# Ordering of the attention head-sum stores on the sync queue, and the tensor engine's wait on drained accumulators before its input transposes

A Trainium2 kernel in raw Bass, reviewed for correctness before it was run.

## The reference

~~~python
import numpy as np
import jax
import jax.numpy as jnp
def _softmax(x, axis=-1):
    return jax.nn.softmax(x, axis=axis)
def _gelu(x):
    return jax.nn.gelu(x, approximate=True)
def _silu(x):
    return jax.nn.silu(x)
def _sigmoid(x):
    return jax.nn.sigmoid(x)
def _layernorm(x, axis=-1, eps=1e-05):
    m = jnp.mean(x, axis=axis, keepdims=True)
    v = jnp.var(x, axis=axis, keepdims=True)
    return (x - m) / jnp.sqrt(v + eps)
def _scatter_add(tgt, idx, src, axis=0):
    return tgt.at[idx].add(src)
def _segment_sum(src, seg, n):
    return jax.ops.segment_sum(src, seg, n)
kernel_name = 'mk_cond_seq_d1_seqx_r2_a3c5b6'
def setup_inputs(seed: int=0):
    np.random.seed(seed)
    _w = jnp.asarray
    def _rec_inputs():
        import jax
        import jax.numpy as jnp
        _rk = jax.random.key(seed)
        x = -0.0003482 + 1 * jax.random.normal(jax.random.fold_in(_rk, 1), (2, 2048, 576), jnp.float32)
        _lenS = 2048 - jax.random.randint(jax.random.fold_in(_rk, 7), (2,), 0, max(1, 2048 // 4) + 1, jnp.int32)
        _lenS2 = 2048 - jax.random.randint(jax.random.fold_in(_rk, 8), (2,), 0, max(1, 2048 // 4) + 1, jnp.int32)
        cond_1152 = 0.00257642 + 1.0011 * jax.random.normal(jax.random.fold_in(_rk, 11), (2, 576), jnp.float32)
        return (x, cond_1152)
    x, cond_1152 = _rec_inputs()
    def _L0_cond_setup():
        import jax, jax.numpy as jnp
        import numpy as np
        H = 576
        NH = 16
        HD = H // NH
        MLP = int(H * 4.0)
        EPS = 1e-06
        def _ln(z, scale=None):
            m = jnp.mean(z, axis=-1, keepdims=True)
            v = jnp.mean(jnp.square(z - m), axis=-1, keepdims=True)
            y = (z - m) * jax.lax.rsqrt(v + EPS)
            if scale is not None:
                y = y * scale
            return y
        key = jax.random.key(seed)
        ks = jax.random.split(key, 16)
        B, N = (16, 512)
        x = jax.random.normal(ks[0], (B, N, H), dtype=jnp.float32)
        c = jax.random.normal(ks[1], (B, H), dtype=jnp.float32)
        def xav(k, fan_in, fan_out):
            lim = np.sqrt(6.0 / (fan_in + fan_out))
            return jax.random.uniform(k, (fan_in, fan_out), jnp.float32, -lim, lim)
        w_mod = 0.02 * jax.random.normal(ks[2], (H, 6 * H), dtype=jnp.float32)
        b_mod = 0.02 * jax.random.normal(ks[3], (6 * H,), dtype=jnp.float32)
        w_qkv = xav(ks[4], H, 3 * H)
        b_qkv = jnp.zeros((3 * H,), jnp.float32)
        g_q = jnp.ones((HD,), jnp.float32)
        g_k = jnp.ones((HD,), jnp.float32)
        w_proj = xav(ks[5], H, H)
        b_proj = jnp.zeros((H,), jnp.float32)
        w1 = xav(ks[6], H, MLP)
        b1 = jnp.zeros((MLP,), jnp.float32)
        w2 = xav(ks[7], MLP, H)
        b2 = jnp.zeros((H,), jnp.float32)
        return dict(x=x, c=c, w_mod=w_mod, b_mod=b_mod, w_qkv=w_qkv, b_qkv=b_qkv, g_q=g_q, g_k=g_k, w_proj=w_proj, b_proj=b_proj, w1=w1, b1=b1, w2=w2, b2=b2)
    _L0_cond_all = _L0_cond_setup()
    _L0_cond_in = {k: v for k, v in _L0_cond_all.items() if k in ('w_mod', 'b_mod', 'w_qkv', 'b_qkv', 'g_q', 'g_k', 'w_proj', 'b_proj', 'w1', 'b1', 'w2', 'b2')}
    del _L0_cond_all
    return {'x': x, 'cond_1152': cond_1152, 'L0_cond_w_mod': _L0_cond_in['w_mod'], 'L0_cond_b_mod': _L0_cond_in['b_mod'], 'L0_cond_w_qkv': _L0_cond_in['w_qkv'], 'L0_cond_b_qkv': _L0_cond_in['b_qkv'], 'L0_cond_g_q': _L0_cond_in['g_q'], 'L0_cond_g_k': _L0_cond_in['g_k'], 'L0_cond_w_proj': _L0_cond_in['w_proj'], 'L0_cond_b_proj': _L0_cond_in['b_proj'], 'L0_cond_w1': _L0_cond_in['w1'], 'L0_cond_b1': _L0_cond_in['b1'], 'L0_cond_w2': _L0_cond_in['w2'], 'L0_cond_b2': _L0_cond_in['b2']}
def reference(x, cond_1152, L0_cond_w_mod, L0_cond_b_mod, L0_cond_w_qkv, L0_cond_b_qkv, L0_cond_g_q, L0_cond_g_k, L0_cond_w_proj, L0_cond_b_proj, L0_cond_w1, L0_cond_b1, L0_cond_w2, L0_cond_b2):
    import jax
    import jax.numpy as jnp
    def _L0_cond_ref(x, c, w_mod, b_mod, w_qkv, b_qkv, g_q, g_k, w_proj, b_proj, w1, b1, w2, b2):
        import jax, jax.numpy as jnp
        import numpy as np
        H = 576
        NH = 16
        HD = H // NH
        MLP = int(H * 4.0)
        EPS = 1e-06
        def _ln(z, scale=None):
            m = jnp.mean(z, axis=-1, keepdims=True)
            v = jnp.mean(jnp.square(z - m), axis=-1, keepdims=True)
            y = (z - m) * jax.lax.rsqrt(v + EPS)
            if scale is not None:
                y = y * scale
            return y
        B, N, _ = x.shape
        mod = jax.nn.swish(c) @ w_mod + b_mod
        sh_msa, sc_msa, g_msa, sh_mlp, sc_mlp, g_mlp = jnp.split(mod, 6, axis=1)
        xn = _ln(x) * (1 + sc_msa[:, None, :]) + sh_msa[:, None, :]
        qkv = xn @ w_qkv + b_qkv
        qkv = qkv.reshape(B, N, 3, NH, HD).transpose(2, 0, 3, 1, 4)
        q, k, v = (qkv[0], qkv[1], qkv[2])
        q = _ln(q, g_q)
        k = _ln(k, g_k)
        attn = jax.nn.softmax(jnp.einsum('bhqd,bhkd->bhqk', q, k) * HD ** (-0.5), axis=-1)
        o = jnp.einsum('bhqk,bhkd->bhqd', attn, v)
        o = o.transpose(0, 2, 1, 3).reshape(B, N, H) @ w_proj + b_proj
        x = x + g_msa[:, None, :] * o
        xn2 = _ln(x) * (1 + sc_mlp[:, None, :]) + sh_mlp[:, None, :]
        h = jax.nn.gelu(xn2 @ w1 + b1, approximate=True)
        x = x + g_mlp[:, None, :] * (h @ w2 + b2)
        return x
    x = _L0_cond_ref(x, cond_1152, L0_cond_w_mod, L0_cond_b_mod, L0_cond_w_qkv, L0_cond_b_qkv, L0_cond_g_q, L0_cond_g_k, L0_cond_w_proj, L0_cond_b_proj, L0_cond_w1, L0_cond_b1, L0_cond_w2, L0_cond_b2)
    return x
_drawn_inputs = setup_inputs
def setup_inputs(seed=0):
    import zlib
    import numpy as np
    out = dict(_drawn_inputs(seed))
    spreads = {'L0_cond_b_qkv': (0.0, 0.33),
     'L0_cond_g_q': (1.0, 0.6),
     'L0_cond_g_k': (1.0, 0.6),
     'L0_cond_b_proj': (0.0, 0.289),
     'L0_cond_b1': (0.0, 0.361),
     'L0_cond_b2': (0.0, 0.329)}
    factors = {'L0_cond_b_mod': 4.309}
    for name, (base, spread) in spreads.items():
        noise = np.random.default_rng([zlib.crc32(name.encode()), seed]).standard_normal(out[name].shape)
        drawn = base * np.exp(spread * noise) if base else spread * noise
        out[name] = jnp.asarray(drawn.astype(out[name].dtype))
    for name, factor in factors.items():
        out[name] = (out[name] * factor).astype(out[name].dtype)
    return out
~~~

## The kernel before

This version failed with a semaphore race:

~~~text
SemaphoreRace: Activation (I-9055) waits for semaphore $160 at_oT_stored >= 144, which can be met by SP (I-402) (incremented it to 112), SP (I-407) (incremented it to 128), SP (I-416) (incremented it to 144) and also by SP (I-428) (incremented it to 160), SP (I-433) (incremented it to 176), SP (I-440) (incremented it to 192): on hardware the wait may pass after either.
~~~

Parts that the change does not touch are left out, as marked.

~~~python
import concourse.bass as bass
import numpy as np
from concourse import mybir
from contextlib import ExitStack
F32 = mybir.dt.float32
F32R = mybir.dt.float32r
F16 = mybir.dt.float16
BF16 = mybir.dt.bfloat16
I32 = mybir.dt.int32
ALU = mybir.AluOpType
ACT = mybir.ActivationFunctionType
AX = mybir.AxisListType
B, N, H = 2, 2048, 576
NH = 16
HD = H // NH
MLP = 4 * H
EPS = 1e-6
P = 128
KF = H // P
KT = H - KF * P
KC = KF + 1
CH = 512
TPC = CH // P
NCH = N // CH
NT = N // P
GH = 4
NG = NH // GH
GW = GH * HD
QK = 2 * GH
VW = 2 * HD + 1
VP = VW + 1
RW = HD + 1
RP = RW + 1
SW = 3 * HD + 1
SP = 112
FT = MLP // P
HALF = H // 2
WS = 64.0
STEPS = NT // 2
UNITS = GH * NCH
LAG = 3
NP = 4
SAFE = 64.0
OT = 2
OS = 3 * 16
# ... lines 46 to 50 left out
class Cut:
    def __init__(self, w, bias, out, cols, thirds=False):
        self.w, self.bias, self.out, self.cols, self.thirds = w, bias, out, cols, thirds
    def part(self, p0, p1, slot, c0):
        row = self.out[p0:p1, slot, :]
        if self.thirds:
            return row.rearrange("p (g t j) -> p g t j", g=NG, t=3)[:, :, c0 // H, :]
        return row[:, c0:c0 + H].rearrange("p (g j) -> p g j", g=NG)
    def grouped(self, ap):
        return ap.rearrange("p (g j) -> p g j", g=NG)
class Cutter:
    PIECE = KC * H
    STAGE = PIECE + 2 * H
    def __init__(self, nc, ctx, tag, stage, mats, w2=None, w2s=None):
        sem = lambda n: ctx.enter_context(nc.semaphore(tag + n))
# ... lines 66 to 143 left out
def modulation(nc, keep, c, w_mod, b_mod, g_q, g_k, b2, gates_dram, w_qkv):
    with ExitStack() as ctx:
        sb = lambda n, s, d: ctx.enter_context(nc.sbuf_tensor(n, s, d))
        sem = lambda n: ctx.enter_context(nc.semaphore(n))
# ... lines 148 to 158 left out
        pcol = ctx.enter_context(nc.psum_tensor("pcol", [P, 512], F32))
        prow = ctx.enter_context(nc.psum_tensor("prow", [P, 4, 512], F32))
# ... lines 161 to 167 left out
        VECS = (0, 1, 3, 4, 2, 5)
# ... lines 169 to 256 left out
                for half in range(2):
                    for k in range(KC):
                        kr = P if k < KF else KT
                        last = nc.tensor.matmul(pair(n)[:, half, :], sT[0:kr, k, :],
                                                wm[0:kr, k, vec * H + half * HALF:vec * H + (half + 1) * HALF],
                                                start=(k == 0), stop=(k == KC - 1))
                last.then_inc(rows_ready, 1)
            pe.wait_ge(ident_done, 1)
            pe.wait_ge(turn_ready, 4)
            for n in range(4):
                for k in range(KC):
                    last = nc.tensor.transpose(pcol[:, (n * KC + k) * B:(n * KC + k + 1) * B], rows[:, n, k * P:(k + 1) * P], keep.ident[0:B, 0:B])
            last.then_inc(cols_ready, 1)
def split_products(xhi, xlo, w, tokens, cols, bias=True):
    for k in range(KF):
        yield xhi[:, k, tokens], w[:, k, cols]
        yield xhi[:, k, tokens], w[:, KF + k, cols]
        yield xlo[:, k, tokens], w[:, k, cols]
    yield xhi[:, KF, tokens], w[:, 8, cols]
    if bias:
        yield xlo[0:97, KF, tokens], w[0:97, 9, cols]
    else:
        yield xlo[0:KT, KF, tokens], w[0:KT, 8, cols]
def attention(nc, keep, x, sums_dram, den_dram, wq):
    with ExitStack() as ctx:
        sb = lambda n, s, d: ctx.enter_context(nc.sbuf_tensor("at_" + n, s, d))
        sem = lambda n: ctx.enter_context(nc.semaphore("at_" + n))
        xf = x.rearrange("b n h -> (b n) h")
        mv = sb("mv", [P, TPC, 2], F32)
        rstd = sb("rstd", [P, 2, TPC], F32)
        xhi = sb("xhi", [P, KC, N], F16)
        xlo = sb("xlo", [P, KC, N], F16)
        total = sb("total", [P, TPC * QK], F32)
        ssq = sb("ssq", [P, 2, 2, TPC * QK], F32)
        stats = ssq[:, :, :, :].rearrange("p a b n -> p (a b n)")[:, 0:TPC * 2 * 6].rearrange("p (i h n) -> p i h n", h=2, n=6)
        qkT = sb("qkT", [SP, 2 * QK, N], F16)
        v32 = sb("v32", [P, 2 * NT, GH, HD], F32)
        v16 = sb("v16", [P, 2, NT, VP], F16)
        vr = sb("vr", [P, 2, NT, RP], F32R)
        traw = sb("traw", [P, QK, HD], F32)
        txc = sb("txc", [P, QK, HD], F32)
        ttotal = sb("ttotal", [P, QK], F32)
        diag = txc[:, :, :].rearrange("p e d -> p (e d)").bitcast(F16)[:, 0:P]
        tssq = sb("tssq", [P, 2, QK], F32)
        tstk = sb("tstk", [P, QK, SP], F16)
        oT = sb("oT", [VW, 2, CH], F32)
        pgate = keep.gate[:, 15:19]
        nmax = mv[:, 0, :]
        def overlaid(*sets):
            size = lambda tensors: sum(-(-int(np.prod(shape[1:])) * (2 if d == F16 else 4) // 32) * 32 for _, shape, d in tensors)
            pad = max(map(size, sets)) - size(sets[-1])
            if pad:
                sets = (*sets[:-1], [*sets[-1], (sets[-1][0][0] + "_pad", [P, pad // 4], F32)])
            made = []
            for n, tensors in enumerate(sets):
                with ExitStack() as one:
                    place = ctx if n == len(sets) - 1 else one
                    made += [place.enter_context(nc.sbuf_tensor("at_" + name, shape, d)) for name, shape, d in tensors]
            return made
        xin, y, aff, stk, raw, xc, p, plo, *_ = overlaid(
            [("xin", [P, 2 * TPC, H], F32),
             ("y", [P, TPC, KC * P], F32),
             ("aff", [P, 2, CH], F32)],
            [("stk", [P, 2, TPC, QK, SP], F16),
             ("raw", [P, TPC, 3 * GW], F32), ("xc", [P, 2, TPC, QK, HD], F32)],
            [("p", [P, NP, 2 * CH], F32),
             ("plo", [P, NP, 2 * CH], F32R)])
        sq = raw[:, :, 0:2 * GW]
        ps = ctx.enter_context(nc.psum_tensor("at_ps", [P, 8, 512], F32))
        mm_bank = lambda i: ps[:, i, :]
        tq_bank = lambda i: ps[:, 4 + i, :].bitcast(F16)
        acc = ps[:, 4:6, :].rearrange("p a n -> p (a n)")
        tile_bank = ps[:, 7, :]
        x_loaded = sem("x_loaded")
        stats_ready, mv_ready, var_ready, rstd_ready, y_ready = sem("stats"), sem("mv"), sem("var"), sem("rstd"), sem("y")
        xt_ready, aff_ready, xhi_ready, xlo_ready = sem("xt"), sem("aff"), sem("xhi"), sem("xlo")
        qkv_ready, raw_ready = sem("qkv"), sem("raw")
        v_ready, total_ready, xc_ready, sq_ready, ssq_ready, msq_ready, hrstd_ready = (
            sem("v"), sem("total"), sem("xc"), sem("sq"), sem("ssq"), sem("msq"), sem("hrstd"))
        yn_ready, yg_ready, high_ready, low_ready = sem("yn"), sem("yg"), sem("high"), sem("low")
        tq_ready, tq_act, tq_dve, fixed = sem("tq"), sem("tq_act"), sem("tq_dve"), sem("fixed")
        scores_ready, exp_done, plo_ready, pv_done = sem("scores"), sem("exp"), sem("plo"), sem("pv")
        oT_ready, oT_stored = sem("oT"), sem("oT_stored")
        t_mm, t_raw, t_total, t_xc, t_sq, t_ssq, t_msq, t_rstd, t_yn, t_yg, t_high, t_low, t_tq, t_evac = (
            sem("t_" + n) for n in ("mm", "raw", "total", "xc", "sq", "ssq", "msq", "rstd", "yn", "yg", "high", "low", "tq", "evac"))
        vh_ready, head_ready = sem("vh"), sem("head")
        g_scores, g_max, g_diag, g_row, g_done = sem("g_scores"), sem("g_max"), sem("g_diag"), sem("g_row"), sem("g_done")
        block = ctx.enter_context(nc.Block())
        @block.sync
        def _(sp):
            with sp.Fori(0, B) as b:
                with sp.Fori(0, NCH) as j:
                    J = b * NCH + j
                    sp.wait_ge(y_ready, J + 1)
                    sp.wait_ge(x_loaded, 16 * J + 16)
                    sp.dma_start(xin[:, bass.ds((j % 2) * TPC, TPC), :],
                                 xf[bass.ds(b * N + j * CH, CH), :].rearrange("(i p) n -> p i n", p=P)).then_inc(x_loaded, 16)
                with sp.Fori(0, NH) as h:
                    for qc in range(NCH):
                        C = b * NCH + qc
                        sp.wait_ge(oT_ready, (b * NH + h) * NCH + qc + 1 + OT)
                        for part, row in ((0, 0), (1, RW)):
                            sp.dma_start(sums_dram[part, bass.ds(C, 1), bass.ds(h * HD, HD), :].rearrange("c d t -> (c d) t"),
                                         oT[row:row + HD, qc % 2, :]).then_inc(oT_stored, 16)
                        sp.dma_start(den_dram[bass.ds(C, 1), bass.ds(h, 1), :].rearrange("c h t -> (c h) t"),
                                     oT[HD:RW, qc % 2, :]).then_inc(oT_stored, 16)
            sp.wait_ge(oT_stored, OS * (B * NG * UNITS + OT))
        @block.gpsimd
        def _(pool):
            def head(it, part, h, done):
                v = v32[:, bass.ds(part * NT, NT), h, :]
                gate = lambda n: pool.tensor_tensor(pgate[:, n:n + 1], keep.eps[:, 0:1], keep.eps[:, 0:1], ALU.add)
                pool.wait_ge(pv_done, done * STEPS + 1)
                gate(0)
                pool.tensor_copy(vr[:, h % 2, :, 0:HD], v)
                pool.tensor_copy(v16[:, h % 2, :, 0:HD], v).then_inc(vh_ready, 1)
                pool.wait_ge(vh_ready, it * GH + h + 1)
                gate(1)
                pool.tensor_tensor(v16[:, h % 2, :, RW:VW], v, v16[:, h % 2, :, 0:HD], ALU.subtract).then_inc(head_ready, 1)
            with pool.Fori(0, B) as b:
                with pool.Fori(0, NCH) as j:
                    J = b * NCH + j
                    pool.wait_ge(mv_ready, J + 1)
                    pool.tensor_tensor(rstd[:, 0, :], mv[:, :, 1], keep.eps[:, 0:TPC], ALU.add).then_inc(var_ready, 1)
                    pool.wait_ge(var_ready, J + 1)
                    pool.tensor_tensor(rstd[:, 1, :], rstd[:, 0, :], keep.power[:, 0:TPC], ALU.pow).then_inc(rstd_ready, 1)
                for j in range(NCH):
                    C = b * NCH + j
                    pool.wait_ge(ssq_ready, C + 2)
                    pool.tensor_tensor(ssq[:, j % 2, 1, :], ssq[:, j % 2, 0, :], keep.head_eps[:, :], ALU.add).then_inc(msq_ready, 1)
                    pool.wait_ge(msq_ready, C + 1)
                    pool.tensor_tensor(ssq[:, j % 2, 1, :], ssq[:, j % 2, 1, :], keep.power[:, 0:TPC * QK], ALU.pow).then_inc(hrstd_ready, 1)
                pool.wait_ge(v_ready, (b + 1) * NCH)
                pool.tensor_tensor(pgate[:, 2:3], keep.eps[:, 0:1], keep.eps[:, 0:1], ALU.add)
                head(b * NG, 0, 0, b * NG * UNITS)
                with pool.Fori(0, NG - 1) as g:
                    it = b * NG + g
                    for h in range(GH):
                        for qc in range(NCH):
                            X = (b * (NG - 1) + g) * NT + h * NCH + qc
                            pool.wait_ge(t_ssq, X + 2)
                            pool.tensor_tensor(tssq[:, 1, :], tssq[:, 0, :], keep.head_eps[:, 0:QK], ALU.add).then_inc(t_msq, 1)
                            pool.wait_ge(t_msq, X + 1)
                            pool.tensor_tensor(tssq[:, 1, :], tssq[:, 1, :], keep.power[:, 0:QK], ALU.pow).then_inc(t_rstd, 1)
                            if qc == 2 and h + 1 < GH:
                                head(it, g % 2, h + 1, it * UNITS + h * NCH)
                    pool.wait_ge(t_raw, (b * (NG - 1) + g + 1) * NT)
                    pool.tensor_tensor(pgate[:, 3:4], keep.eps[:, 0:1], keep.eps[:, 0:1], ALU.add)
                    head(it + 1, (g + 1) % 2, 0, it * UNITS + (GH - 1) * NCH)
                for h in range(1, GH):
                    head(b * NG + NG - 1, (NG - 1) % 2, h, (b * NG + NG - 1) * UNITS + (h - 1) * NCH)
        @block.scalar
        def _(act):
            def store_tq(bank, i, j):
                t0 = (j * TPC + i) * P
                return act.copy(qkT[0:SW, 0:QK, t0:t0 + P], bank[0:SW, :].rearrange("p (e n) -> p e n", e=QK))
            def store_half(b, j):
                for i in range(2):
                    act.wait_ge(tq_ready, (b * NCH + j) * TPC + i + 1)
                    store_tq(tq_bank(i), i, j).then_inc(tq_act, 1)
            def tile_high(X):
                act.wait_ge(t_yg, X)
                act.wait_ge(t_tq, X)
                act.copy(tstk[:, :, 1:1 + HD], txc[:, :, :]).then_inc(t_high, 1)
            def tile_high_again():
                act.copy(tstk[:, 0:GH, 1 + 2 * HD:SW], txc[:, 0:GH, :])
                act.copy(tstk[:, GH:QK, 1 + HD:1 + 2 * HD], txc[:, GH:QK, :]).then_inc(t_high, 1)
            def tile_store(X, part, tile):
                act.wait_ge(t_tq, X + 1)
                act.copy(qkT[0:SW, bass.ds(part * QK, QK), bass.ds(tile * P, P)],
                         tile_bank.bitcast(F16)[0:SW, :].rearrange("p (e n) -> p e n", e=QK)).then_inc(t_evac, 1)
            def keep_oT(done):
                act.wait_ge(pv_done, done * STEPS + 1)
                act.wait_ge(oT_stored, done * OS)
                slot = (done + 1) % 2
                act.copy(oT[:, bass.ds(slot, 1), :].rearrange("p a n -> p (a n)"), acc[0:VW, bass.ds(slot * CH, CH)]).then_inc(oT_ready, 1)
            def exps(unit, u, first=False, cut=None):
                for s in range(STEPS):
                    n = unit * STEPS + s
                    if s == LAG and not first:
                        keep_oT(unit)
                    act.wait_ge(scores_ready, n + 1)
                    act.wait_ge(pv_done, n + 1 - NP + 1 if not first or s >= NP else unit * STEPS + 1)
                    act.activation(p[:, s % NP, :], ps[:, 2 * (s % 2):2 * (s % 2) + 2, :].rearrange("p a n -> p (a n)"),
                                   ACT.Exp).then_inc(exp_done, 1)
                    if cut is None:
                        continue
                    X, part = cut
                    if s == 0 and not first:
                        tile_high(X)
                    if s == 1 and not first:
                        tile_high_again()
                    if s == 2:
                        act.wait_ge(t_mm, X + 1)
                        act.wait_ge(t_ssq, X + 1)
                        act.activation(v32[:, bass.ds(part * NT + u, 1), :, :].rearrange("p a h d -> p (a h d)"), tile_bank[:, 2 * GW:3 * GW],
                                       ACT.Copy, scale=1.0 / WS)
                        act.copy(traw[:, :, :].rearrange("p e d -> p (e d)"), tile_bank[:, 0:2 * GW]).then_inc(t_raw, 1)
                    if s == 4:
                        act.wait_ge(t_xc, X + 1)
                        act.activation(traw[:, :, :], txc[:, :, :], ACT.Square).then_inc(t_sq, 1)
                    if s == 5 and not first:
                        tile_store(X, part, u - 1)
            with act.Fori(0, B) as b:
                with act.Fori(0, NCH) as j:
                    J = b * NCH + j
                    for k in range(KC):
# ... lines 464 to 470 left out
                        act.copy(xhi[:, k, bass.ds(j * CH, CH)], aff[:, k % 2, :]).then_inc(xhi_ready, 1)
                act.wait_ge(pv_done, b * NG * UNITS * STEPS + 1)
                for j in range(NCH + 1):
                    C = b * NCH + j
# ... lines 475 to 499 left out
                def group(g, part, cut):
                    it = b * NG + g
                    X = (b * (NG - 1) + g) * NT
                    exps(it * UNITS, 0, True, (X, part) if cut else None)
                    with act.Fori(1, UNITS) as u:
                        exps(it * UNITS + u, u, False, (X + u, part) if cut else None)
                    if cut:
                        tile_high(X + NT)
                        tile_high_again()
                    keep_oT((it + 1) * UNITS)
                    if cut:
                        tile_store(X + NT, part, NT - 1)
                with act.Fori(0, NG - 1) as g:
                    group(g, (g + 1) % 2, True)
                group(NG - 1, 0, False)
        @block.vector
        def _(dve):
# ... lines 517 to 554 left out
            for n, (s_, credit) in enumerate(((y_ready, 2), (x_loaded, 16), (xlo_ready, 1), (aff_ready, 1), (ssq_ready, 1), (exp_done, 2), (pv_done, 1),
                               (oT_ready, OT), (oT_stored, OS * OT), (g_max, 1),
                                               (t_ssq, 1), (t_high, 1), (t_tq, 1), (t_evac, 2))):
                nc.vector.memset(keep.gate[:, n:n + 1], 0.0).then_inc(s_, credit)
            dve_unsafe = dve.value_load(keep.unsafe[0:1, 0:1], min_val=0, max_val=1)
            with dve.Fori(0, B) as b:
# ... lines 561 to 589 left out
                with dve.Fori(0, NCH - 1) as j:
                    J = b * NCH + j
# ... lines 592 to 603 left out
                for j in range(NCH + 1):
                    C = b * NCH + j
# ... lines 606 to 616 left out
                        store_half(j - 2)
                    if j < NCH:
                        dve.wait_ge(sq_ready, C + 1)
                        nc.vector.tensor_reduce(ssq[:, j % 2, 0, :], sq.rearrange("p i (e d) -> p i e d", e=QK), AX.X, ALU.add).then_inc(ssq_ready, 1)
                    if j >= 1:
                        dve.wait_ge(hrstd_ready, C)
                        a = (j - 1) % 2
                        heads = xc[:, a, :, :, :].rearrange("p i e d -> p (i e) d")
                        nc.vector.scalar_tensor_tensor(out=heads, in0=heads, scalar=HD ** 0.5, in1=bcast(ssq[:, a, 1, :], 2, HD),
                                                       op0=ALU.mult, op1=ALU.mult).then_inc(yn_ready, 1)
                        dve.wait_ge(yn_ready, C)
                        nc.vector.tensor_tensor(xc[:, a, :, 0:GH, :], xc[:, a, :, 0:GH, :], bcast(bcast(keep.gain[:, :], 1, GH), 1, TPC),
                                                ALU.mult).then_inc(yg_ready, 1)
                        part = stk[:, a, :, :, :]
                        dve.wait_ge(high_ready, 2 * C - 1)
                        for e, at in ((0, 1 + HD), (GH, 1 + 2 * HD)):
                            last = nc.vector.tensor_tensor(part[:, :, e:e + GH, at:at + HD], xc[:, a, :, e:e + GH, :],
                                                           part[:, :, e:e + GH, 1:1 + HD], ALU.subtract)
                        last.then_inc(low_ready, 1)
                        dve.wait_ge(high_ready, 2 * C)
                store_half(NCH - 1)
                def group(g, part, cut):
                    it = b * NG + g
                    X = (b * (NG - 1) + g) * NT
                    with dve.If(dve_unsafe > 0):
                        with dve.Fori(0, GH * NT) as n:
                            G, h, i = it * GH * NT + n, n // NT, n % NT
                            dve.wait_ge(g_scores, G + 1)
                            nc.vector.tensor_reduce(nmax[:, 0:1], ps[:, 0:NCH, :].rearrange("p a n -> p (a n)"), AX.X, ALU.max,
                                                    negate=True).then_inc(g_max, 1)
                            dve.wait_ge(g_max, G + 2)
                            nc.vector.tensor_scalar(diag[:, :], keep.ident16[:, :], nmax[:, 0:1], None, ALU.mult).then_inc(g_diag, 1)
                            dve.wait_ge(g_row, G + 1)
                            nc.vector.tensor_copy(qkT[0:1, bass.ds(part * QK + h, 1), bass.ds(i * P, P)].rearrange("p a n -> p (a n)"),
                                                  ps[0:1, 4, 0:P]).then_inc(g_done, 1)
                        dve.nop()
                    low_parts(it * UNITS, 0, True, X if cut else None)
                    with dve.Fori(1, UNITS) as u:
                        low_parts(it * UNITS + u, u, False, X + u if cut else None)
                    if cut:
                        tile_low(X + NT)
                with dve.Fori(0, NG - 1) as g:
                    group(g, g % 2, True)
                group(NG - 1, (NG - 1) % 2, False)
        @block.tensor
        def _(pe):
            def scores(unit, part, h, qc, s):
                pe.wait_ge(exp_done, unit * STEPS + s + 1)
                for a in range(2):
                    last = nc.tensor.matmul(ps[:, 2 * (s % 2) + a, :],
                                            qkT[0:SW, bass.ds(part * QK + GH + h, 1), (2 * s + a) * P:(2 * s + a + 1) * P].rearrange("p a n -> p (a n)"),
                                            qkT[0:SW, bass.ds(part * QK + h, 1), bass.ds(qc * CH, CH)].rearrange("p a n -> p (a n)"),
                                            start=True, stop=True)
                last.then_inc(scores_ready, 1)
            def sums(unit, h, s):
                pe.wait_ge(plo_ready, unit * STEPS + s + 1)
                for a in range(2):
                    high = p[:, s % NP, a * CH:(a + 1) * CH].bitcast(BF16).rearrange("p (n t) -> p n t", t=2)[:, :, 1]
                    nc.tensor.matmul(acc[0:VW, bass.ds((unit % 2) * CH, CH)],
                                     v16[:, h % 2, 2 * s + a, 0:VW], high,
                                     start=(s == 0 and a == 0), stop=False, skip_group_check=True)
                    last = nc.tensor.matmul(acc[0:RW, bass.ds((unit % 2) * CH, CH)],
                                            vr[:, h % 2, 2 * s + a, 0:RW],
                                            plo[:, s % NP, a * CH:(a + 1) * CH],
                                            start=False, stop=(s == STEPS - 1 and a == 1), skip_group_check=True)
                last.then_inc(pv_done, 1)
            def tile_products(X, u, g, some):
                ops = list(split_products(xhi, xlo, wq, bass.ds(u * P, P), slice(None)))
                if some.start == 0:
                    pe.wait_ge(t_evac, X + 1)
                for n in some:
                    l, rhs = ops[n]
                    last = nc.tensor.matmul(tile_bank[:, 0:3 * GW], l, rhs[:, bass.ds((g + 1) * 3 * GW, 3 * GW)],
                                            start=(n == 0), stop=(n == len(ops) - 1))
                if some.stop == len(ops):
                    last.then_inc(t_mm, 1)
            def tile_transposes(X):
                pe.wait_ge(t_low, X)
                pe.wait_ge(t_high, 2 * X + 1)
                for e in range(QK):
                    last = nc.tensor.transpose(tile_bank.bitcast(F16)[0:SW, e * P:(e + 1) * P], tstk[:, e, 0:SW], keep.ident16[:, :])
                last.then_inc(t_tq, 1)
            def transposes(b, j):
                for i in range(TPC):
                    C = b * NCH + j
                    if i == 0:
                        pe.wait_ge(low_ready, C + 1)
                        pe.wait_ge(high_ready, 2 * C + 2)
                    if j == 0 and i == 0:
                        pe.wait_ge(oT_ready, b * NG * UNITS + OT)
                    elif j > 0 and i == 0:
                        pe.wait_ge(tq_act, 2 * C)
                        pe.wait_ge(tq_dve, 2 * C)
                    for e in range(QK):
                        last = nc.tensor.transpose(tq_bank(i)[0:SW, e * P:(e + 1) * P], stk[:, j % 2, i, e, 0:SW], keep.ident16[:, :])
                    last.then_inc(tq_ready, 1)
            pe_unsafe = pe.value_load(keep.unsafe[0:1, 0:1], min_val=0, max_val=1)
            with pe.Fori(0, B) as b:
                def turn(J):
                    pe.wait_ge(y_ready, J + 3)
                    for k in range(KC):
                        pe.wait_ge(aff_ready, J * KC + k + (0 if k else 1))
                        for i in range(TPC):
                            last = nc.tensor.transpose(ps[:, 4 + k % 2, i * P:(i + 1) * P], y[:, i, k * P:(k + 1) * P], keep.ident[:, :])
                        last.then_inc(xt_ready, 1)
                def products(j, tiles):
                    C = b * NCH + j
                    for i in tiles:
                        if j == 0 and i == 0:
                            pe.wait_ge(xlo_ready, (C + 1) * KC + 1)
                            pe.wait_ge(exp_done, b * NG * UNITS * STEPS + 2)
                        elif j > 0 and i % 2 == 0:
                            pe.wait_ge(raw_ready, 2 * C + i // 2 - 1)
                        t0 = (j * TPC + i) * P
                        ops = list(split_products(xhi, xlo, wq, slice(t0, t0 + P), slice(None)))
                        for n, (l, r) in enumerate(ops):
                            last = nc.tensor.matmul(mm_bank(i)[:, 0:3 * GW], l, r[:, 0:3 * GW],
                                                    start=(n == 0), stop=(n == len(ops) - 1))
                        if i % 2:
                            last.then_inc(qkv_ready, 1)
                pe.wait_ge(oT_ready, b * NG * UNITS + OT)
                with pe.Fori(0, NCH - 1) as j:
                    turn(b * NCH + j)
                products(0, (0, 1))
                turn(b * NCH + NCH - 1)
                products(0, (2, 3))
                for j in range(NCH):
                    if j > 0:
                        products(j, range(TPC))
                    if j >= 2:
                        transposes(b, j - 2)
                transposes(b, NCH - 2)
                transposes(b, NCH - 1)
                def group(g, part, cut):
                    it = b * NG + g
                    X0 = (b * (NG - 1) + g) * NT
                    def keys_ready():
                        pe.wait_ge(tq_act, 2 * (b + 1) * NCH)
                        pe.wait_ge(tq_dve, 2 * (b + 1) * NCH)
                        pe.wait_ge(raw_ready, 2 * (b + 1) * NCH)
                        pe.wait_ge(t_evac, X0 + 2)
                    with pe.If(pe_unsafe > 0):
                        with pe.Fori(0, GH * NT) as n:
                            G, h, i = it * GH * NT + n, n // NT, n % NT
                            keys_ready()
                            pe.wait_ge(oT_ready, it * UNITS + OT)
                            pe.wait_ge(g_max, G + 1)
                            for c in range(NCH):
                                last = nc.tensor.matmul(ps[:, c, :], qkT[0:RW, bass.ds(part * QK + h, 1), bass.ds(i * P, P)].rearrange("p a n -> p (a n)"),
                                                        qkT[0:RW, bass.ds(part * QK + GH + h, 1), c * CH:(c + 1) * CH].rearrange("p a n -> p (a n)"),
                                                        start=True, stop=True)
                            last.then_inc(g_scores, 1)
                            pe.wait_ge(g_diag, G + 1)
                            nc.tensor.matmul(ps[0:1, 4, 0:P], keep.ones16[:, 0:1], diag[:, :], start=True, stop=True).then_inc(g_row, 1)
                        pe.wait_ge(g_done, (it + 1) * GH * NT)
                        pe.nop()
                    def attend(h, qc, first=False):
                        u = h * NCH + qc
                        unit, X = it * UNITS + u, X0 + u
                        if first:
                            keys_ready()
                        for s in range(STEPS):
                            scores(unit, part, h, qc, s)
                            if s == LAG and isinstance(qc, int):
                                pe.wait_ge(head_ready, it * GH + h + 1)
                            if s == LAG:
                                pe.wait_ge(oT_ready, unit - 1 + OT)
                            if s >= LAG:
                                sums(unit, h, s - LAG)
                            elif not first:
                                sums(unit - 1, h - 1 if isinstance(qc, int) else h, s - LAG + STEPS)
                            if cut and s < 2:
                                tile_products(X, u, g, range(7 * s, 7 * s + 7))
                            if cut and s == 4 and not first:
                                pe.wait_ge(t_raw, X + 1)
                                tile_transposes(X)
                    for h in range(GH):
                        attend(h, 0, first=(h == 0))
                        with pe.Fori(1, NCH) as qc:
                            attend(h, qc)
                    for s in range(STEPS - LAG, STEPS):
                        sums((it + 1) * UNITS - 1, GH - 1, s)
                    if cut:
                        pe.wait_ge(t_raw, X0 + NT)
                        tile_transposes(X0 + NT)
                with pe.Fori(0, NG - 1) as g:
                    group(g, g % 2, True)
                group(NG - 1, (NG - 1) % 2, False)
def head_rows(k):
    f, end = k * P, min((k + 1) * P, H)
    while f < end:
        h, d = f // HD, f % HD
        heads = (end - f) // HD if d == 0 else 0
        width = heads * HD if heads else min(HD - d, end - f)
        yield f - k * P, f - k * P + width, h, max(heads, 1)
        f += width
def mlp(nc, keep, x, sums_dram, den_dram, rden_dram, out, w_proj, b_proj, w1_in, b1, w2, gates_dram):
    with ExitStack() as ctx:
        sb = lambda n, s, d: ctx.enter_context(nc.sbuf_tensor("ml_" + n, s, d))
        sem = lambda n: ctx.enter_context(nc.semaphore("ml_" + n))
        xf = x.rearrange("b n h -> (b n) h")
        outf = out.rearrange("b n h -> (b n) h")
        gates = sb("gates", [P, B, 3, H], F32)
        held = sb("held", [P, 2 * 3 * CH], F32)
        tok = held[:, 0:TPC * KC * P].rearrange("p (i n) -> p i n", i=TPC)
        slot = held[:, :].rearrange("p (s v n) -> p s v n", s=2, v=3)
        total = lambda k: slot[:, k % 2, 0, :]
        x1 = sb("x1", [P, 2 * TPC, H], F32)
        part = sb("part", [P, 2, H], F32)
        DW = NH * N // P
        den_half = lambda t, b: t[b * NCH:(b + 1) * NCH, :, :].rearrange("c h t -> (c h t)").rearrange("(p n) -> p n", p=P)
        stats = sb("stats", [P, TPC, 2, 6], F32)
        mv = sb("mv", [P, TPC, 2], F32)
        rstd = sb("rstd", [P, 2, TPC], F32)
        aff = sb("aff", [P, 2, CH], F32)
        ohi = sb("ohi", [P, KC, CH], F16)
        olo = sb("olo", [P, KC, CH], F16)
        xhi = sb("xhi", [P, KC, CH], F16)
        xlo = sb("xlo", [P, KC, CH], F16)
        g32 = sb("g32", [P, 2, CH], F32)
        hid = sb("hid", [P, 2, FT, CH], F16)
# ... lines 838 to 844 left out
        ps = ctx.enter_context(nc.psum_tensor("ml_ps", [P, 8, 512], F32))
# ... lines 846 to 856 left out
        CHUNKS = B * NCH
        ADD_AT, HIGH_AT, LOW_AT = ({f0 + 3 * k: k for k in range(KC)} for f0 in (1, 2, 3))
# ... lines 859 to 862 left out
        WITH_DOWN = ((0, 1), (2, 3), (4,), ())
# ... lines 864 to 1122 left out
class Keep:
    def __init__(self, ctx, nc):
        sb = lambda n, s, d: ctx.enter_context(nc.sbuf_tensor(n, s, d))
# ... lines 1126 to 1135 left out
def dit_block(nc, x, c, w_mod, b_mod, w_qkv, b_qkv, g_q, g_k, w_proj, b_proj, w1, b1, w2, b2, out, o_dram, gates_dram):
    sums_dram = nc.dram_tensor("head_sums", (2, B * NCH, H, CH), F32, kind="Internal").ap()
    den_dram = nc.dram_tensor("head_den", (B * NCH, NH, CH), F32, kind="Internal").ap()
    rden_dram = nc.dram_tensor("head_rden", (B * NCH, NH, CH), F32, kind="Internal").ap()
    with ExitStack() as ctx:
        keep = Keep(ctx, nc)
        with nc.sbuf_tensor("wq", [P, 10, 3 * H], F16) as wq:
# ... lines 1143 to 1145 left out
_INS = ["x", "cond_1152"] + ["L0_cond_" + n for n in
        ("w_mod", "b_mod", "w_qkv", "b_qkv", "g_q", "g_k", "w_proj", "b_proj", "w1", "b1", "w2", "b2")]
def kernel(**inputs):
# ... lines 1149 to 1153 left out
    for name in _INS:
        a = _np.ascontiguousarray(inputs[name])
        arrays[f"in_{name}"] = a
        args.append(nc.dram_tensor(f"in_{name}", a.shape, mybir.dt.from_np(a.dtype), kind="ExternalInput").ap())
    out = nc.dram_tensor("out_0", (B, N, H), F32, kind="ExternalOutput").ap()
    o_dram = nc.dram_tensor("attention_out", (B, N, H), F32, kind="Internal").ap()
    gates_dram = nc.dram_tensor("gates_row", (B * 3 * H,), F32, kind="Internal").ap()
# ... lines 1161 to 1163 left out
~~~

## The change

Each attention unit leaves a 73-row accumulator that ScalarE copies into one of two `oT` slots, and the sync engine stores it to DRAM with three DMAs that all count on `oT_stored`. The change makes the sync engine wait until every earlier unit's stores have landed before it issues the next three, so each `oT_stored` threshold names one fixed set of DMAs. It also moves the tensor engine's wait for drained accumulators into `turn`, next to the transposes that write those PSUM banks again.

~~~diff
--- before.py
+++ after.py
@@ -353,8 +353,9 @@
                                  xf[bass.ds(b * N + j * CH, CH), :].rearrange("(i p) n -> p i n", p=P)).then_inc(x_loaded, 16)
                 with sp.Fori(0, NH) as h:
                     for qc in range(NCH):
                         C = b * NCH + qc
+                        sp.wait_ge(oT_stored, OS * ((b * NH + h) * NCH + qc + OT))
                         sp.wait_ge(oT_ready, (b * NH + h) * NCH + qc + 1 + OT)
                         for part, row in ((0, 0), (1, RW)):
                             sp.dma_start(sums_dram[part, bass.ds(C, 1), bass.ds(h * HD, HD), :].rearrange("c d t -> (c d) t"),
                                          oT[row:row + HD, qc % 2, :]).then_inc(oT_stored, 16)
@@ -713,8 +714,9 @@
             pe_unsafe = pe.value_load(keep.unsafe[0:1, 0:1], min_val=0, max_val=1)
             with pe.Fori(0, B) as b:
                 def turn(J):
                     pe.wait_ge(y_ready, J + 3)
+                    pe.wait_ge(oT_ready, b * NG * UNITS + OT)
                     for k in range(KC):
                         pe.wait_ge(aff_ready, J * KC + k + (0 if k else 1))
                         for i in range(TPC):
                             last = nc.tensor.transpose(ps[:, 4 + k % 2, i * P:(i + 1) * P], y[:, i, k * P:(k + 1) * P], keep.ident[:, :])
@@ -733,9 +735,8 @@
                             last = nc.tensor.matmul(mm_bank(i)[:, 0:3 * GW], l, r[:, 0:3 * GW],
                                                     start=(n == 0), stop=(n == len(ops) - 1))
                         if i % 2:
                             last.then_inc(qkv_ready, 1)
-                pe.wait_ge(oT_ready, b * NG * UNITS + OT)
                 with pe.Fori(0, NCH - 1) as j:
                     turn(b * NCH + j)
                 products(0, (0, 1))
                 turn(b * NCH + NCH - 1)
~~~

## The check

The check is the build for the chip, then a run in the instruction-level simulator with its race detector on. The run must end, and the outputs must be finite and agree with the reference within bounds. The ways it can end:

A. it passes
B. a data race: two accesses to the same memory (SBUF, PSUM or DRAM) that nothing orders, a PSUM bank conflict among them
C. a semaphore race: a wait that different increments can meet, or an increment or clear that is not ordered with a wait and can change what the wait sees
D. deadlock or hang: instructions wait on each other for ever, whether the build finds the cycle, the simulator stops, or the run times out
E. NaN or inf turns up in an output or on the way
F. wrong values: finite, but they differ from the reference by more than the check allows
G. a read of memory that was never written or still holds another tile's data, or an access out of bounds
H. the build refuses the kernel: no space, an operand or instruction that the hardware rules do not allow, or a check of the builder such as low-precision accumulation
I. the chip stops the program with an error

## The review, before the run

**`oT_stored`, the reported race.** With U = (b·NH + h)·NCH + qc, VectorE first gives a credit of `OS * OT` = 96, and each unit then adds 48. ScalarE's `act.wait_ge(oT_stored, done * OS)` guards the write of unit done−1 into slot (done−1)%2. Unit done−3 used that slot last.
- At done = 3 the threshold is 144, which is the credit plus the three DMAs of unit 0.
- Before the change, unit 1's DMAs could be in flight together with unit 0's, so their increments could fill the count. The Trainium skill's DMA page warns of exactly this when DMAs in flight share a semaphore.
- The new line `sp.wait_ge(oT_stored, OS * ((b * NH + h) * NCH + qc + OT))` asks for 96 before U = 0, 144 before U = 1 and 192 before U = 2.
- In general, unit done−2 is issued only after 48·done has been reached. That is the same value ScalarE waits for, so no later DMA can contribute to it.
- The three DMAs of one unit remain unordered among themselves, but every threshold is a whole multiple of 48 and needs all three.

**Index agreement.** NG·UNITS = 4·16 = 64 = NH·NCH, so the sync loop and the ScalarE unit number agree across batches. NCH is even, so `qc % 2` equals unit % 2 and matches `slot = (done + 1) % 2`. The final wait of 48·(128 + 2) = 6240 equals 96 + 128·48.

**Deadlock.** The new sync wait concerns only DMAs that the sync engine has already issued, plus the credit.
- ScalarE in unit U needs unit U−3 stored. That needs `oT_ready` for U−3, which came two units earlier.
- TensorE at `s == LAG` needs `oT_ready >= unit + 1`, so units up to unit−2 are copied out.
- ScalarE copies unit U−1 after `pv_done >= 8U + 1`. Except where U is the first unit of a group, TensorE's last sums for U−1 are at steps 0 to 2 of unit U, before its own wait. There is no cycle.

**Moved `oT_ready` wait.** `turn` writes banks 4 and 5, which are `acc`.
- The wait `pe.wait_ge(oT_ready, b * NG * UNITS + OT)` now stands after the `y_ready` wait and before the first transpose. No TensorE write lies between the old place and the new one.
- The first `turn` of each batch still meets it before any write. The value is 2 for b = 0 and 66 for b = 1.
- Later calls find it already met. After the VectorE credit only ScalarE raises the semaphore, in order, and it raises it no further until the batch's sums have run.
- `products` uses banks 0 to 3 and has its own `exp_done` wait. `transposes` keeps its own `oT_ready` wait.

**Overlay at the batch boundary.** `xin` shares bytes with `p` and `plo`. For J = 4, `y_ready >= 5` does not protect them. However, the sync engine reaches that load only after `oT_ready >= 66`, and ScalarE raised that after the last `pv_done`. The reads of `p` and `plo` are therefore over. Safe.

**DRAM.** Each (part, C, h) block of `sums_dram` and each (C, h) row of `den_dram` is written once. The last sync wait stands before the block ends and the MLP starts.

**Banks while attending.** Scores use banks 0 to 3, the two accumulators alternate between 4 and 5, and tile work uses 7. ScalarE reads one accumulator bank while TensorE writes the other. The `t_evac` counts hold, including group starts through `keys_ready`.

**Shapes and build.** Rows 0–35, 36 and 37–72 are the two sum parts and the denominator. The new waits use the same kind of loop-variable arithmetic as existing ones. Numerics are unchanged.

**Least trust.** The earlier report concerns unit 3 of batch 0, so the earlier run gives no evidence that later units, batch 1 or the MLP are clean. The MLP's loads of sums, denominators and gates, and their semaphores, are mostly not shown. A second shared DMA semaphore or an unordered pair there is the main remaining risk. No shown line leaves a suspicion open.

Chances: A 0.60, B 0.11, C 0.13, D 0.04, E 0.02, F 0.06, G 0.02, H 0.01, I 0.01

Forecast: A

## The result

The version passed the check.

## Why

**The store counter decides the result.** The earlier version failed because ScalarE's wait on `at_oT_stored >= 144` could be met by two groups of increments. The tool lists SP increments to 112, 128 and 144, and then to 160, 176 and 192. With the VectorE credit `OS * OT` = 96, these are the three stores of unit 0 and the three of unit 1. Both groups could be in flight together, so a count of 144 did not prove that unit 0 had landed.

The new line `sp.wait_ge(oT_stored, OS * ((b * NH + h) * NCH + qc + OT))` closes this. It asks for 96 before unit 0, 144 before unit 1 and 48·(U + 2) before unit U. ScalarE asks for 48·done in `keep_oT(done)`. The earliest DMA that could push the count past that value belongs to unit done−2, and it is issued only after 48·done is reached. Each threshold of 144 or more is therefore met by one fixed set of increments. The thresholds of 48 and 96 are met by the credit alone, before any store is issued.

**The `oT` slots.** `slot = (done + 1) % 2` holds unit done−1 and last held unit done−3. The count 48·done is the credit plus units 0 to done−3, which is exactly what the overwrite needs.

**No cycle.** In code order the sync engine waits and then issues its stores. Each new wait depends only on the credit and on stores already issued. ScalarE's copy of unit U−1 needs the store of unit U−3, whose data was copied two units earlier.

**Small slips that would break it.** Without `OT`, unit 1 would wait for 48, which the credit already covers, and the reported race would return. With one unit too many, unit 0 would wait for 144 while only 96 exists, and the sync engine would hang. Without `b * NH`, batch 1 would pass on old counts and the stores of its units could overlap again.

**The moved accumulator wait.** `turn` transposes into banks 4 and 5, which are `acc`. The wait `pe.wait_ge(oT_ready, b * NG * UNITS + OT)` stands ahead of those transposes, with a value of 2 for batch 0 and 66 for batch 1. ScalarE's read of the last accumulator is then complete. The order may not rest on this wait alone. In batch 1 the sync engine issues the first load of `xin` only after its own wait for `oT_ready` at 66, so if the VectorE lines left out compute `y` from that load, the `y_ready` wait in `turn` already implies the same order.

**What the evidence does not settle.** The earlier run reports only the semaphore race. The two edits were run together, so nothing shows whether moving the `oT_ready` wait was needed; by the code, both places come before the first write to the accumulator banks. No run of a version with only the store wait is shown. The lines left out, most of the MLP among them, are covered by the pass and not by an argument here. The time lost by putting the stores in sequence was not measured in anything shown.

## On a chip

The Trainium skill's page "DMA: Bandwidth & Descriptors" says that a DMA's 16 counts can arrive in pieces, some of them at once when a DMA issued from the sync engine uses fewer than 16 engines, and that only the full count means the data has landed; the new wait relies only on full counts with no later unit in flight, so the ordering should carry over. A run on a chip is not shown, so the real timing of the stores, their cost in sequence and the accuracy of ScalarE's `Exp` there stay open.

## The review in hindsight

The forecast was right. The deciding step was the sentence "unit done−2 is issued only after 48·done has been reached", which set the sync engine's threshold against ScalarE's. The thresholds that the review lists, 96, 144 and 192, agree with the earlier report, where the first group of increments ends at 144 and the second at 192.

The review also checked that the new wait depends only on stores already issued, which spoke against a deadlock, and that no TensorE write lies between the old and new places of the `oT_ready` wait. Its remaining doubt about parts not shown was fair, since the one report printed from the earlier run concerns the third `keep_oT`; the pass has now answered it for the simulator.

One small gap is that the review did not say outright that, on the lines shown, the moved wait leaves the order against the accumulator banks as it was, although its points on that wait amount to this. It argued that the move is safe and left open whether it was needed.

## What to carry to other kernels

When several DMAs count on one semaphore, write down for each wait which DMAs must have landed, and check that no later DMA can be issued before that count is reached. A threshold that is arithmetically right can still be met by the wrong increments, as the earlier run showed at 144. When a wait is added on the issuing engine, check with the starting credit included that the first trip can pass and that the second trip cannot pass early.
